# A change to a kernel

A Trainium2 kernel in raw Bass. Each change is traced through the code before it is run; then its result is given, and at the end why.

## The inputs

From the reference program:

~~~python
kernel_name = 'mk_adaln_d2_jaxref_r8_8990a8'
~~~

The reference program's inputs, by name, type and shape:

~~~text
L0_attn_hidden_states: float32 [4, 1024, 128]
L0_attn_Wq: float32 [128, 1024]
L0_attn_Wk: float32 [128, 256]
L0_attn_Wv: float32 [128, 256]
L0_attn_Wo: float32 [1024, 128]
L0_ffn_gate_w: float32 [8, 128]
L0_ffn_w1: float32 [8, 128, 352]
L0_ffn_w2: float32 [8, 176, 128]
L0_c: float32 [4, 128]
L0_wmod: float32 [128, 768]
L1_attn_W_in: float32 [128, 256]
L1_attn_conv_w: float32 [128, 1, 4]
L1_attn_conv_b: float32 [128]
L1_attn_W_xproj: float32 [128, 33]
L1_attn_log_A: float32 [128, 16]
L1_attn_D_param: float32 [128]
L1_attn_W_out: float32 [128, 128]
L1_ffn_router_w: float32 [128, 8]
L1_ffn_w1: float32 [8, 128, 512]
L1_ffn_w2: float32 [8, 512, 128]
L1_ffn_bias: float32 [1, 1, 128]
L1_c: float32 [4, 128]
L1_wmod: float32 [128, 768]
~~~

## The kernel

This version passes the check below. Parts that the changes do not touch are left out, as marked.

~~~python
from contextlib import ExitStack
import numpy as np
import concourse.bass as bass
from concourse import mybir
F32 = mybir.dt.float32
F32R = mybir.dt.float32r
I32 = mybir.dt.int32
BF16 = mybir.dt.bfloat16
ALU = mybir.AluOpType
ACT = mybir.ActivationFunctionType
AX = mybir.AxisListType.X
P = 128
BATCH, SEQ, HID = 4, 1024, 128
TOK = BATCH * SEQ
TILES = TOK // P
TPB = SEQ // P
BANK = 512
H, HKV, D = 16, 4, 64
E0, F0 = 8, 176
E1, F1 = 8, 512
NST = 16
TAPS = 4
CAPACITY = TOK // E1
THETA = 10000.0
EPS = 1e-5
NEG = -1e30
class Count:
    def __init__(self, sem):
        self.sem, self.value = sem, 0
class Queues:
    ENGINES = ("tensor", "vector", "scalar", "gpsimd", "sync")
    def __init__(self, nc, ctx):
        self.nc, self.ctx = nc, ctx
        self.todo = {e: [] for e in self.ENGINES}
        self.counts = {}
        self.met = {}
    def count(self, name):
        if name not in self.counts:
            self.counts[name] = Count(self.ctx.enter_context(self.nc.semaphore(name)))
        return self.counts[name]
    def put(self, engine, issue, wait=(), signal=None, step=1):
        todo = self.todo[engine]
        for name, value in wait:
            if self.met.get((engine, name), 0) < value:
                self.met[engine, name] = value
# ... lines 46 to 52 left out
        return signal, count.value
    def pe(self, issue, wait=(), signal=None):
        return self.put("tensor", issue, wait, signal)
    def dve(self, issue, wait=(), signal=None):
        return self.put("vector", issue, wait, signal)
    def act(self, issue, wait=(), signal=None):
        return self.put("scalar", issue, wait, signal)
    def pool(self, issue, wait=(), signal=None):
        return self.put("gpsimd", issue, wait, signal)
    def dma(self, out, in_, signal, wait=(), engine="sync"):
        if in_.dtype == F32R:
            out, in_ = out.bitcast(F32), in_.bitcast(F32)
        return self.put(engine, lambda e: e.dma_start(out, in_), wait, signal, 16)
    def run(self):
        todo, self.todo = self.todo, {e: [] for e in self.ENGINES}
        def emit(e, items):
            for issue, sem, n in items:
                if issue is None:
                    e.wait_ge(sem, n)
                elif sem is None:
                    issue(e)
                else:
                    issue(e).then_inc(sem, n)
        with self.nc.Block() as block:
            for name in self.ENGINES:
                if todo[name]:
                    def body(e, items=todo[name]):
                        emit(e, items)
                    {"tensor": block.tensor, "vector": block.vector, "scalar": block.scalar,
                     "gpsimd": block.gpsimd, "sync": block.sync}[name](body)
def modulation(q, nc, layer, c_t, wmod, mod_t, gate_bc, rows_bc=None):
    with ExitStack() as ctx:
        ct = ctx.enter_context(nc.sbuf_tensor(f"ct{layer}", [P, BATCH], F32))
        sct = ctx.enter_context(nc.sbuf_tensor(f"sct{layer}", [P, BATCH], F32))
        wm = ctx.enter_context(nc.sbuf_tensor(f"wm{layer}", [P, 6 * HID], F32))
        sign = ctx.enter_context(nc.sbuf_tensor(f"sign{layer}", [P, BATCH, HID], F32))
        size = ctx.enter_context(nc.sbuf_tensor(f"size{layer}", [P, BATCH, HID], F32))
        ps_col = ctx.enter_context(nc.psum_tensor(f"ps_col{layer}", [P, 6, BATCH], F32))
        ps_row = [ctx.enter_context(nc.psum_tensor(f"ps_row{layer}{w}", [P, BATCH, HID], F32)) for w in range(2)]
        in_c = q.dma(ct[:, :], c_t, "mod_in")
        in_w = q.dma(wm[:, :], wmod, "mod_in")
        got_c = q.act(lambda e: e.activation(sct[:, :], ct[:, :], ACT.Silu), [in_w], "mod_silu")
        for j in range(6):
            cols = q.pe(lambda e, j=j: e.matmul(ps_col[:, j, :], wm[:, j * HID:(j + 1) * HID], sct[:, :],
                                                start=True, stop=True), [got_c, in_w], "mod_pe")
        t = q.dve(lambda e: e.tensor_copy(mod_t[:, :, :], ps_col[:, :, :]), [cols], "mod_dve")
        for j in (1, 4):
            q.dve(lambda e, j=j: e.tensor_scalar(mod_t[:, j, :], ps_col[:, j, :], 1.0, None, ALU.add), [t], "mod_dve")
        for w, j in enumerate((2, 5)):
            for b in range(BATCH):
# ... lines 103 to 105 left out
            t = q.dve(lambda e, w=w: e.tensor_scalar(sign[:, :, :], ps_row[w][:, :, :], 0.0, 2.0, ALU.is_ge, ALU.mult),
                      [rows, t], "mod_dve")
            t = q.dve(lambda e: e.tensor_scalar(sign[:, :, :], sign[:, :, :], -1.0, None, ALU.add), [t], "mod_dve")
            t = q.dve(lambda e, w=w: e.tensor_tensor(size[:, :, :], ps_row[w][:, :, :], sign[:, :, :], ALU.mult),
                      [t], "mod_dve")
            t = q.dve(lambda e, w=w: e.scalar_tensor_tensor(gate_bc[w][:, :, :], size[:, :, :], 0.25, sign[:, :, :],
                                                            ALU.max, ALU.mult), [t], "mod_dve")
        if rows_bc is not None:
            for w, j in enumerate((3, 4)):
                for b in range(BATCH):
                    rows = q.pe(lambda e, w=w, j=j, b=b: e.matmul(
                        ps_row[w][:, b, :], sct[:, b:b + 1].to_broadcast([P, P]), wm[:, j * HID:(j + 1) * HID],
                        start=True, stop=True), [t], "mod_pe")
                q.dve(lambda e, w=w: e.tensor_scalar(rows_bc[w][:, :, :], ps_row[w][:, :, :], float(w), None, ALU.add),
                      [rows], "mod_dve")
        q.run()
def layernorm_t(q, nc, name, x, mod_t, shift, scale, h_t, ident, eps, rows_bc=None, h=None):
    with ExitStack() as ctx:
        stats = ctx.enter_context(nc.sbuf_tensor(f"stats{name}", [P, TILES, 6], F32))
        mv = ctx.enter_context(nc.sbuf_tensor(f"mv{name}", [P, TILES, 2], F32))
        std = ctx.enter_context(nc.sbuf_tensor(f"std{name}", [P, TILES], F32))
        rstd = ctx.enter_context(nc.sbuf_tensor(f"rstd{name}", [P, TILES], F32))
        nmr = ctx.enter_context(nc.sbuf_tensor(f"nmr{name}", [P, TILES], F32))
        xn = h if h is not None else ctx.enter_context(nc.sbuf_tensor(f"xn{name}", [P, TILES, HID], F32))
        ps = [ctx.enter_context(nc.psum_tensor(f"ps_ln{name}{i}", [P, BANK], F32)) for i in range(4)]
        for i in range(TILES):
            t = q.dve(lambda e, i=i: e.bn_stats(stats[:, i, :], x[:, i, :]), (), "ln_stats")
        for i in range(TILES):
            t = q.dve(lambda e, i=i: e.bn_aggr(mv[:, i, :], stats[:, i, :]), [t], "ln_stats")
        t_std = q.act(lambda e: e.activation(std[:, :], mv[:, :, 1], ACT.Sqrt, bias=eps[:, 0:1]), [t], "ln_std")
        t = q.dve(lambda e: e.reciprocal(rstd[:, :], std[:, :]), [t_std], "ln_stats")
        t = q.dve(lambda e: e.scalar_tensor_tensor(nmr[:, :], mv[:, :, 0], -1.0, rstd[:, :], ALU.mult, ALU.mult),
                  [t], "ln_stats")
        free = [None] * 4
        for i in range(TILES):
            put = q.dve if i % 2 else q.pool
            t_n = put(lambda e, i=i: e.tensor_scalar(xn[:, i, :], x[:, i, :], rstd[:, i:i + 1], nmr[:, i:i + 1],
                                                     ALU.mult, ALU.add), [t], "ln_norm_dve" if i % 2 else "ln_norm_pool")
            n = i // 4
            if rows_bc is not None:
                for op, r in ((ALU.mult, 1), (ALU.add, 0)):
                    t_n = put(lambda e, i=i, op=op, r=r: e.tensor_tensor(xn[:, i, :], xn[:, i, :], rows_bc[r][:, i // TPB, :], op),
                              [t_n], "ln_norm_dve" if i % 2 else "ln_norm_pool")
            w = [t_n] + ([free[n % 4]] if i % 4 == 0 and free[n % 4] else [])
            t_t = q.pe(lambda e, i=i, n=n: e.transpose(ps[n % 4][:, (i % 4) * P:(i % 4 + 1) * P], xn[:, i, :],
                                                       ident[:, :]), w, "ln_tr")
            if i % 4 == 3:
                b = i // TPB
                cols = slice(n * BANK, (n + 1) * BANK)
                if rows_bc is not None:
                    free[n % 4] = q.act(lambda e, n=n, cols=cols: e.activation(h_t[:, cols], ps[n % 4][:, :], ACT.Copy),
                                        [t_t], "ln_out_act")
                elif n % 2:
                    free[n % 4] = q.dve(lambda e, n=n, b=b, cols=cols: e.tensor_scalar(
                        h_t[:, cols], ps[n % 4][:, :], mod_t[:, scale, b:b + 1], mod_t[:, shift, b:b + 1],
                        ALU.mult, ALU.add), [t_t], "ln_out_dve")
                else:
                    free[n % 4] = q.act(lambda e, n=n, b=b, cols=cols: e.activation(
                        h_t[:, cols], ps[n % 4][:, :], ACT.Identity, bias=mod_t[:, shift, b:b + 1],
                        scale=mod_t[:, scale, b:b + 1]), [t_t], "ln_out_act")
        q.run()
def attention(q, nc, a, h_t, gate_bc, ident, ident_b):
    G = H // HKV
    NPAIR = G // 2
    NQB = SEQ // P
    NCH = SEQ // BANK
    x = h_t[:, :].rearrange("p (t n) -> p t n", n=HID)
    with ExitStack() as ctx:
        def sb(name, shape, dt=F32):
            return ctx.enter_context(nc.sbuf_tensor(name, shape, dt))
        def pb(name, shape):
            return ctx.enter_context(nc.psum_tensor(name, shape, F32))
        wq = sb("wq", [P, H * D])
        wk = sb("wk", [P, HKV, 2, D])
        wv = sb("wv", [P, HKV * D])
        wo = sb("wo", [P, H // 2, HID])
        cos, sin = sb("cos", [P, SEQ]), sb("sin", [P, SEQ])
        mask_b = sb("mask_b", [P, 2, P], BF16)
        x1 = [sb(f"x1_{i}", [P, G, SEQ], F32R) for i in range(2)]
        x2 = [sb(f"x2_{i}", [P, G, SEQ], F32R) for i in range(2)]
        k1 = [sb(f"k1_{i}", [P, SEQ], F32R) for i in range(3)]
        kl_dup = sb("kl_dup", [P, SEQ], F32R)
        k2 = [[sb(f"k2_{i}{j}", [P, SEQ], F32R) for j in range(2)] for i in range(3)]
        v = [sb(f"v_{i}", [P, NQB, D]) for i in range(2)]
        rot = [sb(f"rot{i}", [P, BANK]) for i in range(2)]
        other = [sb(f"other{i}", [P, BANK]) for i in range(2)]
        mask_f = sb("mask_f", [P, 2, P])
        prob = [sb(f"prob{i}", [P, BANK]) for i in range(4)]
        attn_t = sb("attn_t", [P, H // 2, SEQ])
        neg_m = [sb(f"neg_m{i}", [P, G * NQB]) for i in range(2)]
        row_l = [sb(f"row_l{i}", [P, G * NQB]) for i in range(2)]
        ln_l = sb("ln_l", [P, G * NQB])
        neg_lse = sb("neg_lse", [P, G * NQB])
        lse_hi = [sb(f"lse_hi{i}", [G * NQB, P], F32R) for i in range(2)]
        lse_lo = [sb(f"lse_lo{i}", [G * NQB, P], F32R) for i in range(2)]
        scaled = sb("scaled", [P, 4, HID])
        RING = 7
        ring = pb("ring", [P, RING * BANK])
        ps_o = pb("ps_o", [P, BANK])
        loads = [(w[:, :, i, :], a[n].rearrange("k (g d) -> k g d", g=HKV))
                 for w, n in ((wk, "wk"),) for i in range(2)]
        loads += [(wq[:, :], a["wq"]), (cos[:, :], a["cos"]), (sin[:, :], a["sin"]),
                 (wv[:, :], a["wv"]), (mask_f[:, :, :], a["masks"]),
                 (wo[:, :, :], a["wo"].rearrange("(c p) n -> p c n", p=P))]
        for out, in_ in loads:
            loaded = q.dma(out, in_, "attn_in")
        t_mask = q.dve(lambda e: e.tensor_copy(mask_b[:, :, :], mask_f[:, :, :]), [loaded], "attn_const_dve")
        for i in range(2):
            for h in range(G):
                lo = 0 if h % 2 else D
                q.pool(lambda e, i=i, h=h, lo=lo: e.memset(x2[i][lo:lo + D, h, :].bitcast(F32), 0.0), (), "attn_const")
        for i in range(3):
            for odd in range(2):
                lo = 0 if odd else D
                t = q.pool(lambda e, i=i, odd=odd, lo=lo: e.memset(k2[i][odd][lo:lo + D, :].bitcast(F32), 0.0),
                           (), "attn_const")
                consts = q.pool(lambda e, i=i, odd=odd, lo=lo: e.memset(k2[i][odd][lo:lo + 2, :].bitcast(F32), 1.0),
                                [t], "attn_const")
        q.act(lambda e: e.preload_act_table_set("natural_log_exp_and_others"))
        ring_free = [[] for _ in range(RING)]
        state = {"at": 0, "o_free": [], "v_done": {}}
        def take(n):
            if state["at"] + n > RING:
                state["at"] = 0
            i = state["at"]
            state["at"] = (i + n) % RING
            return range(i, i + n), ring[:, i * BANK:(i + n) * BANK], sum((ring_free[j] for j in range(i, i + n)), [])
        def release(banks, tokens):
            for j in banks:
                ring_free[j] = tokens
        pv_done = {}
        x_free = {}
        a_done = {}
        ready_k, ready_x = {}, {}
        def project(g):
            b, kv = g // HKV, g % HKV
            buf = g % 2
            begun = []
            def begin_v():
                banks, ps, free = take(1)
                for n in range(NQB):
                    t0 = b * SEQ + n * P
                    t = q.pe(lambda e, n=n, t0=t0: e.matmul(ps[:, n * D:(n + 1) * D], h_t[:, t0:t0 + P],
                                                            wv[:, kv * D:(kv + 1) * D], start=True, stop=True),
                             [loaded] + free if n == 0 else (), "v_pe" if n == NQB - 1 else None)
                t = q.act(lambda e: e.activation(v[buf][:, :, :], ps.rearrange("p (n d) -> p n d", n=NQB), ACT.Copy),
                          [t] + pv_done.get(g - 2, []), "v_copy")
                release(banks, [t])
                state["v_done"][g] = t
            def begin(weights, c):
                n = state["rotations"] = state.get("rotations", -1) + 1
                i = n % 2
                banks, ps, free = take(1)
                cols = slice(b * SEQ + c * BANK, b * SEQ + (c + 1) * BANK)
                cc = slice(c * BANK, (c + 1) * BANK)
                t = q.pe(lambda e: e.matmul(ps, weights, h_t[:, cols], start=True, stop=True), [loaded] + free, "proj_pe")
                old = state.get(("split", i), [])
                q.dve(lambda e: e.tensor_tensor(rot[i][:, :], ps, cos[:, cc], ALU.mult), [t] + old, "rot_dve")
                t = q.dve(lambda e: e.stream_shuffle(other[i][:, :], ps, [k ^ 1 for k in range(32)]), (), "rot_dve")
                release(banks, [t])
                t = q.pool(lambda e: e.tensor_tensor(other[i][:, :], other[i][:, :], sin[:, cc], ALU.mult), [t], "rot_pool")
                t = q.pool(lambda e: e.tensor_tensor(rot[i][:, :], rot[i][:, :], other[i][:, :], ALU.add), [t], "rot_pool")
                return i, t
            def begin_k(c):
                begun.append((split_k, c, *begin(wk[:, kv, :, :], c)))
            def begin_q(pair, c):
                w0 = (kv * NPAIR + pair) * P
                begun.append((split_q(pair), c, *begin(wq[:, w0:w0 + P], c)))
            def split_k(c, i, t):
                cc = slice(c * BANK, (c + 1) * BANK)
# ... lines 276 to 278 left out
                t = q.dve(lambda e: e.scalar_tensor_tensor(kl_dup[:, cc], rot[i][:, :], scale,
                                                           k1[g % 3][:, cc].bitcast(F32), ALU.mult, ALU.subtract),
                          [t] + a_done.get(g - 1, []), "k_split")
                for odd in range(2):
                    lo = D if odd else 0
                    t = q.dve(lambda e, odd=odd, lo=lo: e.tensor_copy(
                        k2[g % 3][odd][lo:lo + D, cc], kl_dup[lo:lo + D, cc].bitcast(F32)), [t], "k_split")
                ready_k[g] = [t]
                state["split", i] = [t]
            def split_q(pair):
                def run(c, i, t):
                    cc = slice(c * BANK, (c + 1) * BANK)
                    hi = []
                    for odd in range(2):
                        lo = D if odd else 0
                        h = 2 * pair + odd
                        t_hi = q.dve(lambda e, lo=lo, h=h: e.tensor_copy(x1[buf][lo:lo + D, h, cc], rot[i][lo:lo + D, :]),
                                     [t] + x_free.get((g - 2, pair), []), "q_split")
                        hi.append(t_hi)
                        ready_x[g, h, c] = q.dma(x2[buf][lo:lo + D, h, cc], x1[buf][lo:lo + D, h, cc],
                                                 f"x2_q{buf}", [t_hi, consts] + x_free.get((g - 2, pair), []))
                    for odd in range(2):
                        lo, far = (D, 0) if odd else (0, D)
                        h = 2 * pair + odd
                        t = q.dve(lambda e, lo=lo, far=far, h=h: e.tensor_tensor(
                            x1[buf][far:far + D, h, cc], rot[i][lo:lo + D, :], x1[buf][lo:lo + D, h, cc].bitcast(F32),
                            ALU.subtract), [hi[odd]], "q_split")
                        ready_x[g, h] = [t]
                    state["split", i] = [t]
                return run
            def split():
                f, c, i, t = begun.pop(0)
                f(c, i, t)
            def both(f, *args):
                def run():
                    f(*args)
                    if len(begun) > 1:
                        split()
                return run
            steps = [(2.5, both(begin_k, c)) for c in range(NCH)]
            steps += [(2.5, both(begin_q, pair, c)) for pair in range(NPAIR) for c in range(NCH)]
            steps += [(0.1, split), (1.0, begin_v)]
            return steps
        def first_pass(g):
            buf = g % 2
            units = []
            waiting = []
            def exp_of(i):
                banks, ps, n, col, t_m = waiting.pop(0)
                t_e = q.act(lambda e: e.activation(ps[:, 0:n], ps[:, 0:n], ACT.Exp, bias=neg_m[buf][:, col:col + 1],
                                                   accum_out=row_l[buf][:, col:col + 1]), [t_m], "s1_exp")
                release(banks, [t_e])
                state["last_exp"] = t_e
            def unit(h, qb):
                def run():
                    n = (qb + 1) * P
                    banks, ps, free = take(-(-n // BANK))
                    col = h * NQB + qb
                    qs = slice(qb * P, (qb + 1) * P)
                    first = True
                    for c0 in range(0, n, BANK):
                        c1 = min(c0 + BANK, n)
                        diag = c1 == n
                        q.pe(lambda e, c0=c0, c1=c1: e.matmul(ps[:, c0:c1], x1[buf][:, h, qs], k1[g % 3][:, c0:c1],
                                                              start=True, stop=False),
                             (ready_k[g] + ready_x[g, h] + free) if first else ())
                        q.pe(lambda e, c0=c0, c1=c1, diag=diag: e.matmul(
                            ps[:, c0:c1], x1[buf][:, h, qs], kl_dup[:, c0:c1], start=False, stop=not diag))
                        first = False
                    t = q.pe(lambda e: e.matmul(ps[:, n - P:n], ident_b[:, :], mask_b[:, 0, :], start=False, stop=True),
                             [t_mask], "s1_pe")
                    t_m = q.dve(lambda e: e.tensor_reduce(neg_m[buf][:, col:col + 1], ps[:, 0:n], AX, ALU.max, negate=True),
                                [t] + state.get(("lse_free", g - 2), []), "s1_max")
                    a_done[g] = [t]
                    waiting.append((banks, ps, n, col, t_m))
                    if len(waiting) > 1:
                        exp_of(0)
                return run
            turns = [qb for i in range(NQB // 2) for qb in (NQB - 1 - i, i)]
            for h in range(G):
                for qb in turns:
                    units.append(((qb + 1) * 0.14 + 0.2, unit(h, qb)))
            units.append((0.1, lambda: exp_of(0)))
            units.append((0.1, lambda: finish_rows(g)))
            return units
        def finish_rows(g):
            buf = g % 2
            t = q.act(lambda e: e.activation(ln_l[:, :], row_l[buf][:, :], ACT.Ln), [state["last_exp"]] + state.get("lse_t", []),
                      "lse_ln")
            t = q.dve(lambda e: e.tensor_tensor(neg_lse[:, :], neg_m[buf][:, :], ln_l[:, :], ALU.subtract),
                      [t] + state.get("lse_pe", []), "lse_dve")
            state["lse_t"] = [t]
            state["lse_free", g] = [t]
        def place_rows(g):
            buf = g % 2
            banks, ps, free = take(1)
            t = q.pe(lambda e: e.transpose(ps[0:G * NQB, 0:P], neg_lse[:, :], ident[:, :]), state["lse_free", g] + free, "lse_pe")
            state["lse_pe"] = [t]
            old = state.get(("rows", buf), [])
            t_hi = q.dve(lambda e: e.tensor_copy(lse_hi[buf][:, :], ps[0:G * NQB, 0:P]), [t] + old, "lse_dve")
            t_lo = q.dve(lambda e: e.tensor_tensor(lse_lo[buf][:, :], ps[0:G * NQB, 0:P], lse_hi[buf][:, :].bitcast(F32),
                                                   ALU.subtract), [t_hi], "lse_dve")
            release(banks, [t_lo])
            for h in range(G):
                lo = 0 if h % 2 else D
                for k, part in enumerate((lse_hi, lse_lo)):
                    t = q.dma(x2[buf][lo + k:lo + k + 1, h, :], part[buf][h * NQB:(h + 1) * NQB, :], f"x2_rows{buf}",
                              [t_lo, consts] + x_free.get((g - 2, NPAIR - 1), []))
            state["rows", buf] = [t]
        def second_pass(g):
            b, kv = g // HKV, g % HKV
            buf = g % 2
            steps = []
            work = []
            for pair in range(NPAIR):
                for c in range(NCH):
                    nk = (c + 1) * BANK // P
                    for kb in range(nk):
                        off = max(kb * P - c * BANK, 0)
                        work.append((pair, c, kb, off, kb * P >= c * BANK, kb == nk - 1))
            pending = []
            def product():
                (pair, c, kb, off, _, last), t_p, n = pending.pop(0)
                w = BANK - off
                for odd in range(2):
                    wait = [t_p[odd]] + ([state["v_done"][g]] + state["o_free"] if kb == 0 else [])
                    t = q.pe(lambda e, odd=odd: e.matmul(
                        ps_o[odd * D:(odd + 1) * D, off:BANK], v[buf][:, kb, :],
                        prob[2 * (n % 2) + odd][:, 0:w], start=kb == 0, stop=last), wait, "pv_pe")
                state["prob", n % 2] = [t]
                pv_done[g] = [t]
                if last:
                    t = q.dve(lambda e: e.tensor_copy(attn_t[:, kv * NPAIR + pair, c * BANK:(c + 1) * BANK], ps_o[:, :]),
                              [t] + state.get(("wo_pe", c), []), "o_copy")
                    state["o_free"] = [t]
                    state["o_last"] = t
            def step(item):
                def run():
                    pair, c, kb, off, diag, last = item
                    w = BANK - off
                    q0 = c * BANK + off
                    n = state.setdefault("steps", 0)
                    state["steps"] += 1
                    tokens = []
                    for odd in range(2):
                        h = 2 * pair + odd
                        ks = slice(kb * P, (kb + 1) * P)
                        banks, ps, free = take(1)
                        wait = free + state["rows", buf] + [ready_x[g, G - 1, NCH - 1]]
                        q.pe(lambda e, odd=odd, h=h, ks=ks, ps=ps: e.matmul(
                            ps[:, 0:w], k1[g % 3][:, ks], x1[buf][:, h, q0:q0 + w], start=True, stop=False), wait)
                        t = q.pe(lambda e, odd=odd, h=h, ks=ks, ps=ps: e.matmul(
                            ps[:, 0:w], k2[g % 3][odd][:, ks], x2[buf][:, h, q0:q0 + w], start=False, stop=not diag),
                            (), None if diag else "s2_pe")
                        if diag:
                            t = q.pe(lambda e, ps=ps: e.matmul(ps[:, 0:P], ident_b[:, :], mask_b[:, 1, :],
                                                                 start=False, stop=True), (), "s2_pe")
                        t = q.act(lambda e, odd=odd, ps=ps: e.activation(prob[2 * (n % 2) + odd][:, 0:w], ps[:, 0:w],
                                                                  ACT.Exp), [t] + state.get(("prob", n % 2), []), "s2_exp")
                        release(banks, [t])
                        tokens.append(t)
                    x_free[g, pair] = [("s2_pe", q.counts["s2_pe"].value)]
                    if pending:
                        product()
                    pending.append((item, tokens, n))
                return run
            steps = [((BANK - item[3]) / BANK * 1.8 + 0.1, step(item)) for item in work]
            steps.append((0.9, lambda: product()))
            return steps
        def output(b, n):
            if n == 0:
                state["x_in"] = q.dma(x[:, b * TPB:(b + 1) * TPB, :], a["x"][b].rearrange("(t p) n -> p t n", p=P),
                                      f"x_again{b % 2}", [h_done[b]])
            x_in = state["x_in"]
            banks, ps, free = take(1)
            for c in range(H // 2):
                t = q.pe(lambda e, c=c: e.matmul(ps[:, 0:HID], attn_t[:, c, n * P:(n + 1) * P], wo[:, c, :],
                                                 start=c == 0, stop=c == H // 2 - 1),
                         [state["o_last"]] + free if c == 0 else (), "wo_pe" if c == H // 2 - 1 else None)
            state["wo_pe", n * P // BANK] = [t]
            i, tile = n % 4, b * TPB + n
            t = q.dve(lambda e: e.tensor_tensor(scaled[:, i, :], ps[:, 0:HID], gate_bc[:, b, :], ALU.mult),
                      [t] + state.get(("res", i), []), "wo_scale")
            release(banks, [t])
            state["res", i] = [q.pool(lambda e: e.tensor_tensor(x[:, tile, :], x[:, tile, :], scaled[:, i, :], ALU.add),
                                      [t, x_in], "wo_add")]
        h_done = {}
        groups = BATCH * HKV
        order = []
        def spread(steps, start):
            total = sum(cost for cost, _ in steps)
            used = 0.0
            for cost, step in steps:
                order.append((start + used / total, step))
                used += cost
            return total
        for g in range(groups):
            def projected(g=g):
                h_done[g // HKV] = ("proj_pe", q.counts["proj_pe"].value)
            turn = project(g)
            before_pair_1 = sum(cost for cost, _ in turn[:2 * NCH])
            total = spread(turn + [(0.0, projected)] + first_pass(g), g)
            lag = before_pair_1 / total
            spread(second_pass(g), g + 1 + lag - 1e-6)
            order.append((g + 1.04, lambda g=g: place_rows(g)))
            if g % HKV == HKV - 1:
                for n in range(TPB):
                    order.append((g + 2 + lag + (0.02 if n < TPB // 2 else 0.04) * n, lambda g=g, n=n: output(g // HKV, n)))
        for _, step in sorted(order, key=lambda item: item[0]):
            step()
        q.run()
def route(q, nc, name, ctx, h_t, gate, loaded, iota, tri=None, capacity=None, slotted=None):
    NE = 8
    shape = [P, TILES, NE]
    if capacity is None:
        combine = ctx.enter_context(nc.sbuf_tensor(f"combine{name}", shape, F32))
    else:
        slot = ctx.enter_context(nc.sbuf_tensor("slot", [P, 2, TILES], I32))
        weight = ctx.enter_context(nc.sbuf_tensor("weight", [P, 2, TILES], F32))
    def sb(n, s=shape):
        return ctx.enter_context(nc.sbuf_tensor(f"{n}{name}", s, F32))
    ps = ctx.enter_context(nc.psum_tensor(f"ps_route{name}", shape, F32))
    prob, tmp, cand = sb("r_prob"), sb("r_tmp"), sb("r_cand")
    mask = [sb("r_mask0"), sb("r_mask1")]
    top = [sb("r_top0", [P, TILES]), sb("r_top1", [P, TILES])]
    red = sb("r_red", [P, TILES])
    for i in range(TILES):
        t = q.pe(lambda e, i=i: e.matmul(ps[:, i, :], h_t[:, i * P:(i + 1) * P], gate[:, :], start=True, stop=True),
                 [loaded], "route_pe")
    chain = [t]
    def dve(f):
        chain[0] = q.dve(f, [chain[0]], "route_dve")
    def over(v):
        return v[:, :].rearrange("p (t o) -> p t o", o=1).to_broadcast(shape)
    io = iota[:, :].rearrange("p (o n) -> p o n", o=1).to_broadcast(shape)
    dve(lambda e: e.tensor_reduce(red[:, :], ps[:, :, :], AX, ALU.max))
    dve(lambda e: e.tensor_tensor(tmp[:, :, :], ps[:, :, :], over(red), ALU.subtract))
    chain[0] = q.act(lambda e: e.activation(tmp[:, :, :], tmp[:, :, :], ACT.Exp), [chain[0]], "route_exp")
    dve(lambda e: e.tensor_reduce(red[:, :], tmp[:, :, :], AX, ALU.add))
    dve(lambda e: e.reciprocal(red[:, :], red[:, :]))
    dve(lambda e: e.tensor_tensor(prob[:, :, :], tmp[:, :, :], over(red), ALU.mult))
    dve(lambda e: e.tensor_copy(tmp[:, :, :], prob[:, :, :]))
    for k in range(2):
        m, tp = mask[k], top[k]
        dve(lambda e, tp=tp: e.tensor_reduce(tp[:, :], tmp[:, :, :], AX, ALU.max))
        dve(lambda e, tp=tp: e.tensor_tensor(cand[:, :, :], tmp[:, :, :], over(tp), ALU.is_equal))
        dve(lambda e: e.tensor_scalar(cand[:, :, :], cand[:, :, :], -float(NE), float(NE), ALU.mult, ALU.add))
        dve(lambda e: e.tensor_tensor(cand[:, :, :], cand[:, :, :], io, ALU.add))
        dve(lambda e: e.tensor_reduce(red[:, :], cand[:, :, :], AX, ALU.min))
        dve(lambda e, m=m: e.tensor_tensor(m[:, :, :], io, over(red), ALU.is_equal))
        if k == 0:
            dve(lambda e, m=m: e.scalar_tensor_tensor(tmp[:, :, :], m[:, :, :], -2.0, tmp[:, :, :], ALU.mult, ALU.add))
    if capacity is None:
        dve(lambda e: e.tensor_tensor(red[:, :], top[0][:, :], top[1][:, :], ALU.add))
        dve(lambda e: e.tensor_scalar(red[:, :], red[:, :], 1e-20, None, ALU.add))
        dve(lambda e: e.reciprocal(red[:, :], red[:, :]))
        for k in range(2):
            dve(lambda e, k=k: e.tensor_tensor(top[k][:, :], top[k][:, :], red[:, :], ALU.mult))
    else:
        ones = sb("r_ones", [P, P])
        t_one = q.pool(lambda e: e.memset(ones[:, :], 1.0), (), "route_pool")
        ps_both = ctx.enter_context(nc.psum_tensor(f"ps_rank{name}", [P, 2, TILES, NE], F32))
        ps_rank, ps_tot = ps_both[:, 0, :, :], ps_both[:, 1, :, :]
        run_a, run_b = sb("r_run_a"), sb("r_run_b")
        for k in range(2):
# ... lines 544 to 551 left out
            while s < TILES:
                dve(lambda e, s=s, src=src, dst=dst: e.tensor_copy(dst[:, 0:s, :], src[:, 0:s, :]))
                dve(lambda e, s=s, src=src, dst=dst: e.tensor_tensor(
                    dst[:, s:TILES, :], src[:, s:TILES, :], src[:, 0:TILES - s, :], ALU.add))
                src, dst = dst, src
                s *= 2
            dve(lambda e, src=src: e.tensor_tensor(src[:, :, :], src[:, :, :], ps_rank[:, :, :], ALU.add))
            late = 2.0 * NE * capacity
            dve(lambda e, src=src: e.tensor_scalar(tmp[:, :, :], src[:, :, :], float(capacity), late, ALU.is_ge, ALU.mult))
            dve(lambda e, src=src: e.tensor_tensor(tmp[:, :, :], tmp[:, :, :], src[:, :, :], ALU.add))
            dve(lambda e: e.scalar_tensor_tensor(tmp[:, :, :], io, float(capacity), tmp[:, :, :], ALU.mult, ALU.add))
            dve(lambda e, k=k: e.tensor_tensor(tmp[:, :, :], tmp[:, :, :], mask[k][:, :, :], ALU.mult))
            dve(lambda e: e.tensor_reduce(red[:, :], tmp[:, :, :], AX, ALU.add))
            dve(lambda e, k=k: e.tensor_copy(slot[:, k, :], red[:, :]))
            slotted(slot, k, chain[0])
# ... lines 567 to 569 left out
    dve(lambda e: e.tensor_tensor(cand[:, :, :], mask[1][:, :, :], over(top[1]), ALU.mult))
    dve(lambda e: e.tensor_tensor(combine[:, :, :], tmp[:, :, :], cand[:, :, :], ALU.add))
    return combine, chain[0]
def split_parts(q, name, src, hi, lo, width, wait=()):
    tokens = []
    for c in range(0, src.shape[1], width):
        cc = slice(c, c + width)
        t = q.act(lambda e, cc=cc: e.activation(hi[:, cc], src[:, cc], ACT.Copy), wait, f"{name}_hi")
        tokens.append(q.pool(lambda e, cc=cc: e.tensor_tensor(lo[:, cc], src[:, cc], hi[:, cc].bitcast(F32), ALU.subtract),
                             [t], f"{name}_lo"))
    return tokens
def experts(q, nc, x, h, weights, combine, picked, rows, gate_bc, ident):
    (h_hi, h_lo, h_done), (w_hi, w_lo, w_done), w2 = h, weights[0], weights[1]
    NCHUNK = TOK // BANK
    NC = E0 * F0 // P
    with ExitStack() as ctx:
        def sb(n, s, dt=F32):
            return ctx.enter_context(nc.sbuf_tensor(f"e_{n}", s, dt))
# ... lines 588 to 590 left out
        both = [sb(f"both{i}", [P, BANK]) for i in range(2)]
        hid = [sb(f"hid{i}", [P, BANK]) for i in range(4)]
        scaled = [sb(f"e_scaled{i}", [P, 4, HID]) for i in range(2)]
        ps_up = [ctx.enter_context(nc.psum_tensor(f"e_up{i}", [P, 2, BANK], F32)) for i in range(2)]
        ps_c = [ctx.enter_context(nc.psum_tensor(f"e_c{i}", [P, BANK], F32)) for i in range(2)]
        ps_dn = ctx.enter_context(nc.psum_tensor("e_dn", [P, 4, HID], F32))
        free = {}
        comb_done = {}
        turns = [0]
        for i in range(2):
            t_zero = q.pool(lambda e, i=i: e.memset(comb_t[i][:, :].bitcast(F32), 0.0), (), "e_zero")
        t = q.dve(lambda e: e.tensor_copy(comb2[:, :, 0, :], combine[:, :, :]), [picked], "e_comb")
        t_comb = q.dve(lambda e: e.tensor_tensor(comb2[:, :, 1, :], combine[:, :, :], comb2[:, :, 0, :].bitcast(F32),
                                                 ALU.subtract), [t], "e_comb")
        def spare():
            i = turns[0] % 2
            turns[0] += 1
            return i, free.get(("c", i), [])
        def transpose_combine(n):
            i, wait = spare()
            for j in range(4):
                t = q.pe(lambda e, j=j: e.transpose(ps_c[i][0:2 * E0, j * P:(j + 1) * P],
                                                    comb2[:, 4 * n + j, :, :].rearrange("p s e -> p (s e)").bitcast(F32),
                                                    ident[:, :]), [t_comb] + wait if j == 0 else (), "e_tr" if j == 3 else None)
            t = q.act(lambda e: e.activation(comb_t[n % 2][0:2 * E0, :], ps_c[i][0:2 * E0, :], ACT.Copy),
                      [t, t_zero] + free.get(("comb_t", n % 2), []), "e_comb_t")
            free["c", i] = [t]
            comb_done[n] = t
        def up_stage(k):
            n, c = divmod(k, NC)
            cols, ps = slice(n * BANK, (n + 1) * BANK), ps_up[k % 2]
            for m in range(2):
# ... lines 623 to 628 left out
                if m == 0:
                    t_s = q.act(lambda e: e.activation(silu[k % 2][:, :], ps[:, 0, :], ACT.Silu),
                                [t] + free.get(("silu", k % 2), []), "e_silu")
            i, wait = spare()
            t_c = q.pe(lambda e: e.matmul(ps_c[i][:, :], rows[:, c * P:(c + 1) * P], comb_t[n % 2][:, :], start=True, stop=True),
                       [comb_done[n]] + wait, "e_rep")
            free["comb_t", n % 2] = [t_c]
            t = q.dve(lambda e: e.tensor_tensor(both[k % 2][:, :], silu[k % 2][:, :], ps[:, 1, :], ALU.mult), [t, t_s], "e_both")
# ... lines 637 to 653 left out
                free["scaled", n % 2] = [q.pool(lambda e: e.tensor_tensor(
                    x[:, 4 * n:4 * n + 4, :], x[:, 4 * n:4 * n + 4, :], sc[:, :, :], ALU.add), [t], "e_add")]
        transpose_combine(0)
        made = []
        LAG = 2
# ... lines 659 to 667 left out
def scatter(q, h, slot, k, slots_in, picked):
    for i in range(TILES):
        t = q.put("gpsimd", lambda e, i=i: e.indirect_dma_start(
            slots_in[k][:, :], bass.IndirectOffsetOnAxis(ap=slot[:, k, i:i + 1], axis=0), h[:, i, :], None,
            bounds_check=E1 * CAPACITY - 1, oob_is_err=False), [picked], f"scatter{k}", 16)
    return t
def capacity_experts(q, nc, x, slot, weight, scattered, w1, w2, bias_bc, gate_bc, ident, slots_in, slots_out, out):
    NE, NF = E1, F1 // P
    NSLOT = NE * CAPACITY
    SB = CAPACITY // P
    NBUF = 3
    w_hi, w_lo, w_done = w1
    with ExitStack() as ctx:
        def sb(n, s, dt=F32):
            return ctx.enter_context(nc.sbuf_tensor(f"c_{n}", s, dt))
# ... lines 683 to 686 left out
        res = [sb(f"res{i}", [P, SB, HID]) for i in range(2)]
        ps_up = [ctx.enter_context(nc.psum_tensor(f"c_up{i}", [P, 2, BANK], F32)) for i in range(2)]
        ps_tr = ctx.enter_context(nc.psum_tensor("c_tr", [P, BANK], F32))
        ps_dn = ctx.enter_context(nc.psum_tensor("c_dn", [P, SB, HID], F32))
        def gather(k, written):
            for i in range(TILES):
                q.put("gpsimd", lambda e, i=i, k=k: e.indirect_dma_start(
                    got[:, k, i, :], None, slots_out[k][:, :], bass.IndirectOffsetOnAxis(ap=slot[:, k, i:i + 1], axis=0),
                    bounds_check=NSLOT - 1, oob_is_err=False), written + zeroed, f"gather{k}_{i // 4}", 16)
        zeroed = [q.dve(lambda e: e.memset(got[:, :, :, :], 0.0), (), "got_zero")]
        free = {}
        split, made = {}, {}
        def fetch(n):
            k, e_, i = n // NE, n % NE, n % NBUF
            split[n] = q.dma(rows[i][:, :, :], slots_in[k][e_ * CAPACITY:(e_ + 1) * CAPACITY, :].rearrange("(s p) n -> p s n", p=P),
                             f"c_rows{i}", [scattered[k]] + free.get(("rows", i), []))
        def begin(n):
            r, i = n % NBUF, n % 2
            for j in range(SB):
                t_t = q.pe(lambda e, j=j: e.transpose(ps_tr[:, j * P:(j + 1) * P], rows[r][:, j, :], ident[:, :]),
                           [split[n]] + free.get("tr", []) if j == 0 else (), "c_tr" if j == SB - 1 else None)
            free["rows", r] = [t_t]
            t = q.dve(lambda e: e.tensor_copy(xt_hi[i][:, :], ps_tr[:, :]), [t_t] + free.get(("up", i), []), "c_xsplit")
            t = q.dve(lambda e: e.tensor_tensor(xt_lo[i][:, :], ps_tr[:, :], xt_hi[i][:, :].bitcast(F32), ALU.subtract),
                      [t], "c_xsplit")
            free["tr"] = [t]
            split[n] = t
# ... lines 714 to 742 left out
        def results():
            return free["res", 0] + free["res", 1]
        def wide(v):
            return v.rearrange("p (t o) -> p t o", o=1).to_broadcast([P, 4, HID])
        first = {}
        def mix_first(m):
            ts = slice(4 * m, 4 * m + 4)
            t = q.dve(lambda e: e.tensor_tensor(got[:, 0, ts, :], got[:, 0, ts, :], wide(weight[:, 0, ts]), ALU.mult),
                      [(f"gather0_{m}", 4 * 16)], "c_mix")
            first[m] = q.dve(lambda e: e.tensor_tensor(got[:, 0, ts, :], got[:, 0, ts, :],
                                                       bias_bc[:, :, :].to_broadcast([P, 4, HID]), ALU.add), [t], "c_mix")
        def mix(m):
            ts, b = slice(4 * m, 4 * m + 4), m * 4 // TPB
            t = q.dve(lambda e: e.tensor_tensor(got[:, 1, ts, :], got[:, 1, ts, :], wide(weight[:, 1, ts]), ALU.mult),
                      [(f"gather1_{m}", 4 * 16)], "c_mix")
            t = q.dve(lambda e: e.tensor_tensor(got[:, 1, ts, :], got[:, 1, ts, :], got[:, 0, ts, :], ALU.add), [t, first[m]], "c_mix")
            t = q.dve(lambda e: e.tensor_tensor(got[:, 1, ts, :], got[:, 1, ts, :], gate_bc[:, b:b + 1, :].to_broadcast([P, 4, HID]),
                                                ALU.mult), [t], "c_mix")
            t = q.dve(lambda e: e.tensor_tensor(x[:, ts, :], x[:, ts, :], got[:, 1, ts, :], ALU.add), [t], "c_mix")
            q.dma(out[b, (m * 4 % TPB) * P:(m * 4 % TPB + 4) * P, :].rearrange("(t p) n -> p t n", p=P), x[:, ts, :], "out", [t])
# ... lines 763 to 786 left out
def selective_scan(q, nc, a, x, h_t, gate_bc):
    FG = P // NST
    NG = HID // FG
    with ExitStack() as ctx:
        def sb(n, s=(P, SEQ), dt=F32):
            return ctx.enter_context(nc.sbuf_tensor(f"m_{n}", list(s), dt))
        def pb(n, s):
            return ctx.enter_context(nc.psum_tensor(f"m_{n}", s, F32))
# ... lines 795 to 808 left out
        scaled = sb("scaled", (P, 4, HID))
# ... lines 810 to 830 left out
        nw = [0]
        def product(lhs, cols, wait):
            i = nw[0] % 2
            nw[0] += 1
            return i, q.pe(lambda e, i=i: e.matmul(ps_w[i][:, :], lhs, cols, start=True, stop=True),
                           wait + w_free[i], "mw_pe")
        old = {}
        def prepare(b):
# ... lines 839 to 890 left out
            def gather(g, r, t_hc):
                for c in range(SEQ // BANK):
                    w0 = P - FG - FG * g
                    t = q.pe(lambda e, c=c: e.matmul(ps_y[c][:, :], fold[:, w0:w0 + P], hc[r][:, c * BANK:(c + 1) * BANK],
                                                     start=g == 0, stop=g == NG - 1),
                             [t_hc] + (old.get(("ysum", b - 1), []) if g == 0 else []), "my_pe")
                old["hc", r] = [t]
                return t
# ... lines 899 to 945 left out
                old["res"] = [q.pool(lambda e, tile=tile: e.tensor_tensor(
                    x[:, tile:tile + 4, :], x[:, tile:tile + 4, :], scaled[:, :, :], ALU.add), [t_s], "mo_add")]
# ... lines 948 to 957 left out
def program(nc, a, out):
    with ExitStack() as ctx:
        q = Queues(nc, ctx)
        def sb(name, shape, dt=F32):
            return ctx.enter_context(nc.sbuf_tensor(name, shape, dt))
# ... lines 963 to 967 left out
        slots_in, slots_out = ([nc.dram_tensor(f"{n}{k}", (E1 * CAPACITY, HID), F32, kind="Internal").ap()
# ... lines 969 to 972 left out
        with nc.sbuf_tensor("x_in", [P, TILES, HID], F32) as x_in:
# ... lines 974 to 989 left out
        with ExitStack() as own:
            def ob(name, shape, dt=F32):
                return own.enter_context(nc.sbuf_tensor(name, shape, dt))
            NC = E0 * F0 // P
# ... lines 994 to 1016 left out
        with ExitStack() as own:
            h = own.enter_context(nc.sbuf_tensor("h_nat", [P, TILES, HID], F32))
            w2 = own.enter_context(nc.sbuf_tensor("w2_1", [P, E1, F1 // P, HID], F32))
            gate = own.enter_context(nc.sbuf_tensor("gate_1", [P, E1], F32))
            iota = own.enter_context(nc.sbuf_tensor("iota_1", [P, E1], F32))
            tri = own.enter_context(nc.sbuf_tensor("tri", [P, P], F32))
            bias = own.enter_context(nc.sbuf_tensor("bias", [P, 1, HID], F32))
# ... lines 1024 to 1028 left out
            w1 = own.enter_context(nc.sbuf_tensor("w1_1", [P, E1 * F1], F32))
            w1_hi, w1_lo = (own.enter_context(nc.sbuf_tensor(f"w1_1{n}", [P, E1 * F1], F32R)) for n in ("hi", "lo"))
# ... lines 1031 to 1038 left out
def constants():
# ... lines 1040 to 1044 left out
    sin = np.repeat(sin, 2, axis=0) * np.tile(np.array([-1.0, 1.0], np.float32), D // 2)[:, None]
# ... lines 1046 to 1050 left out
    return {
        "cos": np.tile(cos, (2, 1)).astype(np.float32),
        "sin": np.tile(sin, (2, 1)).astype(np.float32),
# ... lines 1054 to 1056 left out
        "expert_rows": np.tile(np.arange(E0 * F0)[None, :] // F0 == np.arange(E0)[:, None], (2, 1)).astype(np.float32),
        "iota": np.tile(np.arange(E0, dtype=np.float32), (P, 1)),
# ... lines 1059 to 1061 left out
def kernel(**inputs):
# ... lines 1063 to 1081 left out
    for name, value in fields.items():
        value = np.ascontiguousarray(value)
        arrays[f"in_{name}"] = value
        aps[name] = nc.dram_tensor(f"in_{name}", value.shape, mybir.dt.from_np(value.dtype), kind="ExternalInput").ap()
    out = nc.dram_tensor("out_x", (BATCH, SEQ, HID), F32, kind="ExternalOutput").ap()
# ... lines 1087 to 1090 left out
~~~

## The check

Each version is built for the chip and then run in the instruction-level simulator with its race detector on. The run must end, and the outputs must be finite and agree with the reference within bounds. A version can fail by a data race, a semaphore race, a deadlock, NaN or inf, wrong values, a read of memory that it has not written, or a refusal by the build. The simulator fills memory that was never written with NaN and refuses most reads of bytes that still belong to an earlier tile.

## Change 1, to the kernel above

~~~diff
--- before.py
+++ after.py
@@ -190,7 +190,7 @@
         rot = [sb(f"rot{i}", [P, BANK]) for i in range(2)]
         other = [sb(f"other{i}", [P, BANK]) for i in range(2)]
         mask_f = sb("mask_f", [P, 2, P])
-        prob = [sb(f"prob{i}", [P, BANK]) for i in range(4)]
+        prob = [sb(f"prob{i}", [P, BANK]) for i in range(6)]
         attn_t = sb("attn_t", [P, H // 2, SEQ])
         neg_m = [sb(f"neg_m{i}", [P, G * NQB]) for i in range(2)]
         row_l = [sb(f"row_l{i}", [P, G * NQB]) for i in range(2)]
@@ -404,8 +404,8 @@
                     wait = [t_p[odd]] + ([state["v_done"][g]] + state["o_free"] if kb == 0 else [])
                     t = q.pe(lambda e, odd=odd: e.matmul(
                         ps_o[odd * D:(odd + 1) * D, off:BANK], v[buf][:, kb, :],
-                        prob[2 * (n % 2) + odd][:, 0:w], start=kb == 0, stop=last), wait, "pv_pe")
-                state["prob", n % 2] = [t]
+                        prob[2 * (n % 3) + odd][:, 0:w], start=kb == 0, stop=last), wait, "pv_pe")
+                state["prob", n % 3] = [t]
                 pv_done[g] = [t]
                 if last:
                     t = q.dve(lambda e: e.tensor_copy(attn_t[:, kv * NPAIR + pair, c * BANK:(c + 1) * BANK], ps_o[:, :]),
@@ -433,17 +433,17 @@
                         if diag:
                             t = q.pe(lambda e, ps=ps: e.matmul(ps[:, 0:P], ident_b[:, :], mask_b[:, 1, :],
                                                                  start=False, stop=True), (), "s2_pe")
-                        t = q.act(lambda e, odd=odd, ps=ps: e.activation(prob[2 * (n % 2) + odd][:, 0:w], ps[:, 0:w],
-                                                                  ACT.Exp), [t] + state.get(("prob", n % 2), []), "s2_exp")
+                        t = q.act(lambda e, odd=odd, ps=ps: e.activation(prob[2 * (n % 3) + odd][:, 0:w], ps[:, 0:w],
+                                                                  ACT.Exp), [t] + state.get(("prob", n % 3), []), "s2_exp")
                         release(banks, [t])
                         tokens.append(t)
                     x_free[g, pair] = [("s2_pe", q.counts["s2_pe"].value)]
-                    if pending:
+                    if len(pending) == 2:
                         product()
                     pending.append((item, tokens, n))
                 return run
             steps = [((BANK - item[3]) / BANK * 1.8 + 0.1, step(item)) for item in work]
-            steps.append((0.9, lambda: product()))
+            steps += [(0.9, lambda: product()), (0.9, lambda: product())]
             return steps
         def output(b, n):
             if n == 0:
@@ -457,11 +457,17 @@
                          [state["o_last"]] + free if c == 0 else (), "wo_pe" if c == H // 2 - 1 else None)
             state["wo_pe", n * P // BANK] = [t]
             i, tile = n % 4, b * TPB + n
-            t = q.dve(lambda e: e.tensor_tensor(scaled[:, i, :], ps[:, 0:HID], gate_bc[:, b, :], ALU.mult),
-                      [t] + state.get(("res", i), []), "wo_scale")
-            release(banks, [t])
-            state["res", i] = [q.pool(lambda e: e.tensor_tensor(x[:, tile, :], x[:, tile, :], scaled[:, i, :], ALU.add),
-                                      [t, x_in], "wo_add")]
+            def add():
+                t_s = q.dve(lambda e: e.tensor_tensor(scaled[:, i, :], ps[:, 0:HID], gate_bc[:, b, :], ALU.mult),
+                            [t] + state.get(("res", i), []), "wo_scale")
+                release(banks, [t_s])
+                state["res", i] = [q.pool(lambda e: e.tensor_tensor(x[:, tile, :], x[:, tile, :], scaled[:, i, :], ALU.add),
+                                          [t_s, x_in], "wo_add")]
+            if n:
+                state.pop("add")()
+            state["add"] = add
+            if n == TPB - 1:
+                state.pop("add")()
         h_done = {}
         groups = BATCH * HKV
         order = []
~~~

### Trace

1. The diff, hunk by hunk.
   - `prob` goes from 4 to 6 tiles of `[P, BANK]` F32, which is 4096 more bytes per partition.
   - `product()` and `step` index `prob` and `state["prob", ...]` by `n % 3`.
   - `if pending` becomes `if len(pending) == 2`, and `second_pass` ends with two product steps.
   - `output` puts the `scaled` multiply, the `release(banks, ...)` and the pool add into `add()`. It runs in the next `output`, or at once when `n == TPB - 1`.

2. Space. The attention scope holds these bytes per partition: weights 11264, cos/sin 8192, mask_b 512, x1 and x2 65536, k1 12288, kl_dup 4096, k2 24576, v 4096, rot and other 8192, mask_f 1024, prob 12288, attn_t 32768, statistics 768, lse 2048, scaled 2048. The sum is 189696. `h_t` adds 16384, giving 206080. The Trainium skill's SBUF page gives about 208 KiB usable (212992). The gates, identities and modulation tensors live in `program`, where lines are left out. The total cannot be completed, so a refusal is possible but not shown.

3. Is a `prob` pair overwritten before its product reads it?
   - Steps n=0 and n=1 fill pairs 0 and 1 and only append.
   - Step n=2 fills pair 2, then runs product(0), which sets `state["prob", 0]`.
   - Step n=3 writes pair 0 and waits on that token.
   - In general, step n needs product(n-3), which was queued in step n-1. The wait is always a fresh token.
   - At the end of a group two items are pending and two product steps drain them. `state["steps"]` keeps counting across groups, so the rotation holds.

4. Does the later product disturb `v`, `ps_o` or `attn_t`?
   - The last product of group g is placed 0.9/36.6 = 0.025 before g+2+lag. `begin_v` of g+2 sits at g+2.352 and takes `pv_done[g]`.
   - `ps_o` is guarded by `state["o_free"]` at kb == 0. Products stay in order, so its copy is queued before the next kb == 0.
   - `state["o_last"]` is set before the first `output`, which is placed at g+2+lag.
   - The first `o_copy` of the next batch now comes during item 5, about 0.186 after that point. Outputs 0 to 3 are at 0.00 to 0.06, so `("wo_pe", 0)` is already the n=3 token. These checks close.

5. The deferred `release`. `take` returns `ring_free[j]` and marks nothing as busy; only the later `release` replaces the tokens. Before the change, release followed inside the same `output`. Now the bank of output n keeps its old tokens until output n+1. The question is whether seven banks can be taken in between.

6. Placement. The cost of `turn` is 6·2.5 + 0.1 + 1.0 = 16.1. `first_pass` costs 4·(36·0.14 + 8·0.2) + 0.2 = 26.76. The total is 42.86, and lag = 10/42.86 = 0.2333. For g=3 the outputs stand, relative to 5.2333, at 0, .02, .04, .06, .16, .20, .24, .28. The gap between n=3 and n=4 is 0.10, because the factor changes from 0.02 to 0.04.

7. Steps in the early gaps. `second_pass(4)` costs 2·17.4 + 1.8 = 36.6, with items at 0, .0519, .0915, .1189, .1339, .1858. From 0 to .06 only the item at .0519 and a projection at .0583 take banks besides the outputs and the starting steps. No wrap of seven happens there.

8. The gap from .06 to .16. Let output 3 hold bank B. The takes that follow are:
   - item .0915: B+1, B+2
   - item .1189: B+3, B+4
   - `begin_v` of group 5 at .1190: B+5
   - item .1339: even takes B+6, odd takes B

   All are single takes, so `if state["at"] + n > RING` never skips a bank and the seventh lands on B, modulo 7. The odd matmul pair of item 4 (pair 0, c=1, kb=0) writes B with `start=True` after waiting only on tokens older than output 3. The DVE read of B for output 3 has not been queued yet.

9. Is that write unordered against the DVE read? At .1423 the `first_pass` unit queues a `tensor_reduce` that waits on `s1_pe`, from a matmul later on PE. The TensorE page says MATMULs complete in program order. The deferred multiply is behind that wait on VectorE, so it follows the score write. This pair is ordered the wrong way round: `scaled` is computed from attention scores instead of the `wo` product, and `x` receives finite wrong values.

10. Correction to any idea that only values suffer. The same bank now has two readers: ScalarE's `ACT.Exp` on B for the odd head, waiting on `s2_pe`, and VectorE's `tensor_tensor` on B, waiting on `wo_pe`. Nothing orders these two. The PSUM page counts two engines on one bank × quadrant at once as a collision, reads against reads included.

11. Token damage follows. The exp stored its token with `release(banks, [t])` on B. The late `add()` then runs `release(banks, [t_s])` and replaces it by the `wo_scale` token.
    - With no skip, the unit at .1423 takes B+1 and B+2, output 4 takes B+3, .1731 takes B+4, and .1811 takes B+5 and B+6.
    - Item .1858 takes B again. Its matmul waits for `t_s`, not for the odd exp of item .1339.
    - The PE wait through B+6 covers only the even exp, and product of that item is queued later still.
    - So a PE write and an ACT read of B have no ordering. A skip at the ring end shifts these takes by one bank but restores no lost token.

12. The remaining gaps. From .16 to .20 the takes are 1+2+2 before output 5 takes its own. From .20 to .24 they are again 1+2+2, and the last gap has 1+2+1. The first two of these reach seven only with a skipped bank at the wrap, the last not at all. The last batch has almost no competing takes. Batches 0 to 2 share the .06 to .16 pattern. The operands in `add()` keep their engines and memories. Its `i`, `tile`, `ps`, `banks` and `t` are locals of one call, so late binding does no harm.

13. Weighing. Bank B is reused before its result is read, on every schedule, since the queue order is fixed. It spoils values, and it also leaves PSUM accesses of ACT against DVE and of PE against ACT unordered. The race detector would meet those during the run, before outputs are compared. The forecast is a data race on a ring bank, with wrong values as the next candidate and a space refusal, resting on unseen lines, a distant third.

Verdict before the run: it fails with a data race (chance of passing: 3 in 100).

### Result

The version failed with a data race.

~~~text
PsumBankConflict: PSUM bank conflict (core 0): DVE READ(ring) and the earlier Activation READ(ring) both use PSUM bank 0, partitions 0-31, and nothing orders them: the earlier instruction is Activation instruction #379 and engine DVE is only synchronized with Activation instructions through #374.
Prior Instruction I-10642 : ACT Activation wait:S[s2_pe]>=202 out=[dt.float32@prob3_set:[[512, 128], [1, 512]]] in=[dt.float32@ring_set:[[3584, 128], [1, 512]], 0, 1, 0] func=ActivationFunctionType.Exp  update:S[s2_exp]++1
Current Instruction I-8142 : DVE TensorTensor wait:S[wo_pe]>=4 out=[dt.float32@scaled_set+384:[[512, 128], [1, 128]]] in=[dt.float32@ring_set:[[3584, 128], [1, 128]], dt.float32@gate00_set:[[512, 128], [1, 128]]] op=AluOpType.mult  update:S[wo_scale]++1
~~~

## Trying a fix

Steps 8 and 10 name it: scaled+384 and wo_pe>=4 are output 3; prob3 and s2_pe>=202 are item 4's odd head. Both read bank 0. #379 is that exp; DVE is synchronized only through #374. The repair must queue the pending add before its bank is retaken.

~~~diff
--- before.py
+++ after.py
@@ -230,4 +230,6 @@
             i = state["at"]
             state["at"] = (i + n) % RING
+            if "add" in state and any(j in state["add"][0] for j in range(i, i + n)):
+                state.pop("add")[1]()
             return range(i, i + n), ring[:, i * BANK:(i + n) * BANK], sum((ring_free[j] for j in range(i, i + n)), [])
         def release(banks, tokens):
@@ -464,9 +466,9 @@
                 state["res", i] = [q.pool(lambda e: e.tensor_tensor(x[:, tile, :], x[:, tile, :], scaled[:, i, :], ALU.add),
                                           [t_s, x_in], "wo_add")]
-            if n:
-                state.pop("add")()
-            state["add"] = add
+            if "add" in state:
+                state.pop("add")[1]()
+            state["add"] = (banks, add)
             if n == TPB - 1:
-                state.pop("add")()
+                state.pop("add")[1]()
         h_done = {}
         groups = BATCH * HKV
~~~

A take that reaches the pending bank now queues the multiply and its release first, so the new matmul waits on wo_scale. A late release can no longer replace a newer token. Every added wait names work already queued, so no cycle appears, and no space is added. The three prob pairs keep their tokens. The remaining risk is a second fault past group 4, such as a two-bank score unit retaken before its delayed exp; the counts leave that unlikely. Chance of passing: 93 in 100.

The patched version passed the check.

The run confirms that queueing the pending add inside `take` removes the reported fault and leaves no other that the check sees; the patched version was not run on a chip. The patch cures it. It gives up the full deferral where the bank comes round early, as for output 3. `first_pass` holds banks unmarked in `waiting` too; no run shows that it needs mending.

## Why change 1 failed

The rule, in the message and in the Trainium skill's PSUM page, is that two engines on one bank and quadrant need an order, reads included. The page reports a collision error and wrong read data when the two accesses overlap, so the hazard is real on a chip. In the original kernel, multiply and `release` stood in the same `output` call as the take, so no other take could come between.

The trace in hindsight. The forecast was right. Step 8 decided it, by counting seven takes from .06 to .16, and step 10 named the very pair. The result fixes B as bank 0, so step 11's "With no skip" case holds for batch 0. The wrong values of step 9 and the overwritten token of step 11 (PE write against ACT read) were not shown by a run; both follow from the code, and the patched version has neither, since the release is queued before the bank is reused. The space doubt of step 2 rested on left-out lines of `program`; the failing version got past the build into the run, which settles it.

To carry over. When a read and its `release` are deferred in a ring whose `take` does not mark banks busy, count the banks that are taken or skipped between each take and its release, and compare the largest count with the ring size.
